# A change to a kernel

A Trainium2 kernel in raw Bass. Each change is traced through the code before it is run; then its result is given, and at the end why.

## The inputs

From the reference program:

~~~python
kernel_name = 'mk_early_fusion_d1_tok_img1024_r4_399f87'
~~~

The reference program's inputs, by name, type and shape:

~~~text
x: float32 [64, 3, 64, 64]
txt: float32 [64, 77, 256]
L0_tok_W: float32 [768, 256]
L0_tok_b: float32 [256]
L0_tok_cls_token: float32 [1, 1, 256]
L0_attn_Wq: float32 [256, 256]
L0_attn_Wk: float32 [256, 256]
L0_attn_Wv: float32 [256, 256]
L0_attn_Wo: float32 [256, 256]
L0_attn_bo: float32 [256]
L0_ffn_Wg: float32 [8, 256]
L0_ffn_W1: float32 [8, 512, 256]
L0_ffn_W2: float32 [8, 256, 512]
L0_ffn_W3: float32 [8, 512, 256]
~~~

## The kernel

This version passes the check below. Parts that the changes do not touch are left out, as marked.

~~~python
import concourse.bass as bass
from concourse import mybir
from contextlib import ExitStack
F32 = mybir.dt.float32
BF16 = mybir.dt.bfloat16
F16 = mybir.dt.float16
I32 = mybir.dt.int32
U32 = mybir.dt.uint32
ALU = mybir.AluOpType
ACT = mybir.ActivationFunctionType
AX = mybir.AxisListType
ITEMS, CHANNELS, IMAGE = 64, 3, 64
# ... lines 13 to 17 left out
DIM = 256
ROWS = 1 + PATCHES + TEXT
HEADS, HEAD = 16, 16
EXPERTS, HIDDEN = 8, 512
# ... lines 22 to 24 left out
P = 128
CHUNKS = DIM // P
PER = 4
GROUPS = ITEMS // PER
SPAN = PER * ROWS
LOOP = 8
MASKED = -1e30
ROW = DIM + EXPERTS
# ... lines 33 to 40 left out
QK_SCALE, V_SCALE, P_SCALE = 32.0, 64.0, 4096.0
PAIRS = HEADS // 2
VCOLS = 2 * HEAD + 1
SIDE = HEADS - 1
TAG = 64
class Step:
    def __init__(self, b, turn=None, stride=LOOP):
        self.b, self.turn, self.stride = b, turn, stride
    def n(self, f):
        v = f(self.b)
        return v if self.turn is None else v + (f(self.b + self.stride) - v) * self.turn
FIRST_STEPS, LAST_STEP = 2 * LOOP, 4 * (GROUPS - 1) + 12
LOOP_TURNS = GROUPS // 2 - 3
def run_steps(eng, step):
# ... lines 55 to 59 left out
    for b in range(FIRST_STEPS + LOOP * LOOP_TURNS, LAST_STEP):
        step(Step(b))
def run_experts(eng, step):
    for e in range(2):
        step(Step(e))
    with eng.Fori(0, EXPERTS // 2 - 2) as turn:
        for e in range(2, 4):
            step(Step(e, turn, stride=2))
# ... lines 68 to 107 stand in the diff
    patch_rows = nc.dram_tensor("patch_rows", [ITEMS, PATCHES, DIM], F32).ap()
    stored = nc.dram_tensor("stored", [TOKENS, ROW], F32).ap()
    gate_rows = nc.dram_tensor("gate_rows", [EXPERTS, TOKENS], F32).ap()
    q_rows = nc.dram_tensor("q_rows", [2, DIM, SPAN], F16).ap()
    k_rows = nc.dram_tensor("k_rows", [2, DIM, SPAN], F16).ap()
    ctx = ExitStack()
    with ctx:
        def sb(name, shape, dt=F32):
            return ctx.enter_context(nc.sbuf_tensor(name, shape, dt))
        def sem(name):
            return ctx.enter_context(nc.semaphore(name))
        ident = sb("ident", [P, P])
# ... lines 120 to 140 left out
                return ap
        at = Carve()
        h = at(ITEMS, DIM, parts=ROWS)
        wq, wk, wv, wo = (at(CHUNKS, DIM) for _ in range(4))
        wgT = at(CHUNKS, EXPERTS)
        wg_rows = at(DIM, parts=EXPERTS)
# ... lines 147 to 152 stand in the diff
        K2 = [w.bitcast(F16).rearrange("p (a o t) -> p a o t", o=2, t=SPAN) for w in k2_words]
        working = at.at
        Q2 = [at(PAIRS, SPAN, dt=F16) for _ in range(2)]
        q_parts, k_parts = ([at(CHUNKS, SPAN, dt=F16) for _ in range(2)] for _ in range(2))
        xn = at(PER, DIM, parts=ROWS)
        xT = at(CHUNKS, SPAN)
        prob = [at(4, 4, ROWS, parts=ROWS) for _ in range(2)]
        probT = [at(4, 4, ROWS, dt=F16, parts=ROWS) for _ in range(2)]
        unnormed = at(HEADS, VCOLS, parts=ROWS)
        summed = at(HEADS, HEAD, parts=ROWS)
        attn = at(DIM, parts=ROWS)
        attn_nT = at(CHUNKS, ROWS)
        xn2 = [at(PER, ROW, parts=ROWS) for _ in range(2)]
        x2T = at(CHUNKS, SPAN)
        gate_sb = [at(SPAN, parts=EXPERTS) for _ in range(2)]
        top = at(4, 4, parts=ROWS)
        recip = at(HEADS, parts=ROWS)
# ... lines 170 to 176 left out
        pt.at = working
# ... lines 178 to 187 left out
        low, high, middle, count = (rt(1) for _ in range(4))
# ... lines 189 to 216 left out
        S = ctx.enter_context(nc.psum_tensor("S", [P, 4, 512], F32))
        R = [ctx.enter_context(nc.psum_tensor(f"R{i}", [P, 512], F32)) for i in range(2)]
        B6 = ctx.enter_context(nc.psum_tensor("B6", [P, 512], F32))
        B7 = ctx.enter_context(nc.psum_tensor("B7", [P, 512], F32))
        (s_weights, s_patchw, s_text, s_rows_in) = map(sem, ("s_weights", "s_patchw", "s_text", "s_rows_in"))
        s_images = [sem(f"s_images{i}") for i in range(2)]
        s_columns = sem("s_columns")
        s_build, s_const = sem("s_build"), sem("s_const")
        s_patch, s_patch_sb = sem("s_patch"), sem("s_patch_sb")
        s_patch_out = [sem(f"s_patch_out{i}") for i in range(2)]
        s_wgT, s_wgT_sb = sem("s_wgT"), sem("s_wgT_sb")
        s_ring = sem("s_ring")
        s_free = [sem(f"s_free{i}") for i in range(2)]
# ... lines 230 to 237 stand in the diff
        s_pow = [sem(f"s_pow{i}") for i in range(2)]
        s_rstd = [sem(f"s_rstd{i}") for i in range(2)]
        s_normed = [sem(f"s_normed{i}") for i in range(2)]
        s_bias, s_h_out = sem("s_bias"), sem("s_h_out")
        s_stored = [sem(f"s_stored{i}") for i in range(2)]
        s_gate_out = [sem(f"s_gate_out{i}") for i in range(2)]
        s_sc, s_consts2, s_build2 = map(sem, ("s_sc", "s_consts2", "s_build2"))
        s_dve, s_rowtop, s_abs, s_pe, s_count, s_total, s_expd = map(
            sem, ("s_dve", "s_rowtop", "s_abs", "s_pe", "s_count", "s_total", "s_expd"))
        s_slots, s_slotT, s_slotT_sb = map(sem, ("s_slots", "s_slotT", "s_slotT_sb"))
        s_match, s_onehot, s_list, s_number, s_index = map(
            sem, ("s_match", "s_onehot", "s_list", "s_number", "s_index"))
        s_raw = [sem(f"s_raw{i}") for i in range(2)]
        s_xg = [sem(f"s_xg{i}") for i in range(2)]
        s_ering, s_emoved = sem("s_ering"), sem("s_emoved")
        s_hidden, s_silu, s_hT = map(sem, ("s_hidden", "s_silu", "s_hT"))
        s_wexp, s_tokw, s_y, s_y_sb = map(sem, ("s_wexp", "s_tokw", "s_y", "s_y_sb"))
        s_added = [sem(f"s_added{i}") for i in range(2)]
        block = ctx.enter_context(nc.Block())
# ... lines 257 to 269 stand in the diff
            counts = [k if isinstance(k, int) else eng.to_reg(k) for k in n]
            eng.wait_ge(s_const, 1)
            return counts
        def tile_rows(t):
            return P if t < TILES - 1 else LAST
        @block.sync
        def _(sp):
            xv = x.rearrange("b c (g i) w -> b g c (i w)", g=GRID)
            for t in range(2):
                for c in range(CHANNELS):
                    sp.dma_start(images[t][:, c, :], xv[32 * t:32 * (t + 1), :, c, :]).then_inc(s_images[t], 16)
                if t == 0:
                    sp.dma_start(tokw, tok_W.rearrange("(k p) e -> p k e", p=P)).then_inc(s_patchw, 16)
# ... lines 283 to 295 left out
            for u in range(UNITS):
                t, j = divmod(u, GRID)
                sp.wait_ge(s_patch_sb, u + 1)
                sp.dma_start(by_row[P * t:P * (t + 1), j, :], patch_sb[u % 2]
                             ).then_inc(s_patch_out[u % 2], 16)
            for i in range(2):
                sp.wait_ge(s_patch_out[i], 16 * UNITS // 2)
            sp.dma_start(h[1:1 + PATCHES, :, :], patch_rows.rearrange("b n e -> n b e")).then_inc(s_rows_in, 16)
            def restack(kind, s, which, gpar, first=False):
                parts, rows = (q_parts, q_rows) if kind == "q" else (k_parts, k_rows)
                s_out, s_in, reads = (s_q_out, s_q_in, 4) if kind == "q" else (s_k_out, s_k_in, 8)
                for i in range(2):
                    wait_moved(sp, kind, s, which, i)
                if which(s.b) > 0:
                    sp.wait_ge(s_in, s.n(lambda b: 16 * reads * which(b)))
                for i in range(2):
# ... lines 312 to 318 stand in the diff
                            p0 = 64 * other + 32 * mine
                            sp.dma_start(Q2[gpar][p0:p0 + 32],
                                         rows[mine].rearrange("(a p) t -> p a t", p=32)).then_inc(s_in, 16)
                        else:
                            for o in range(2):
                                p0 = 64 * mine + 32 * other + 16 * o
                                sp.dma_start(K2[gpar][p0:p0 + 16, :, o, :],
# ... lines 326 to 333 stand in the diff
                g, k = divmod(b, PER)
                if k == 2 and 0 <= g - 1 < GROUPS:
                    rows = bass.ds(s.n(lambda b: b - 2 - PER), PER)
                    sp.wait_ge(s_res, s.n(lambda b: b - 2))
                    sp.dma_start(out.rearrange("b s c -> s b c")[:, rows, :], h[:, rows, :]).then_inc(s_h_out, 16)
                if k == 3 and 0 <= g - 2 < GROUPS:
                    par = g % 2
                    wait_moved(sp, "gate", s, lambda b: b // PER - 2)
                    sp.dma_start(gate_rows[:, bass.ds(s.n(lambda b: (b // PER - 2) * SPAN), SPAN)], gate_sb[par]
                                 ).then_inc(s_gate_out[par], 16)
                    wait_moved(sp, "gateT", s, lambda b: b // PER - 2)
                    sp.dma_start(stored.rearrange("(b s) c -> s b c", s=ROWS)[
                        :, bass.ds(s.n(lambda b: b - 3 - 2 * PER), PER), :], xn2[par]).then_inc(s_stored[par], 16)
# ... lines 347 to 355 left out
            sp.dma_start(sc, gate_rows.rearrange("e (g t) -> (e g) t", g=SEGS)).then_inc(s_sc, 16)
            def load_expert(s):
                par = s.b % 2
                if s.b >= 0:
                    sp.wait_ge(s_ering, s.n(lambda e: ering(e - 1, XG_TILES + W_TILES)))
                e = s.n(lambda e: e + 2)
                sp.dma_start(w1_raw[par], W1.rearrange("e (m p) c -> p e m c", p=P)[:, e]).then_inc(s_raw[par], 16)
                sp.dma_start(w3_raw[par], W3.rearrange("e (m p) c -> p e m c", p=P)[:, e]).then_inc(s_raw[par], 16)
                sp.dma_start(w2_raw[par], W2.rearrange("e (m p) c -> p e m c", p=P)[:, e]).then_inc(s_raw[par], 16)
            load_expert(Step(-2))
            load_expert(Step(-1))
            with sp.Fori(0, EXPERTS // 2 - 1) as turn:
                for e in range(2):
                    load_expert(Step(e, turn, stride=2))
            for i in range(2):
                sp.wait_ge(s_added[i], 16 * TILES * EXPERTS // 2)
        @block.gpsimd
        def _(pool):
# ... lines 374 to 379 stand in the diff
                      allow_small_or_imprecise_dtypes=True).then_inc(s_build, 1)
            pool.wait_ge(s_build, 1)
            pool.affine_select(out=ident[:, :], in_=ident[:, :], compare_op=ALU.not_equal, fill=1.0, base=0,
                               pattern=[[-1, P]], channel_multiplier=1)
            pool.affine_select(out=mask, in_=mask, compare_op=ALU.is_ge, fill=MASKED, base=0,
                               pattern=[[0, 4], [-1, ROWS]], channel_multiplier=1)
# ... lines 386 to 389 left out
            pool.tensor_copy(ident_b[:, :], ident[:, :]).then_inc(s_const, 1)
            def power(norm, count):
                pool.wait_ge(s_var[norm], count)
                pool.tensor_tensor(rstd[norm], spread[norm], minus_half, ALU.pow).then_inc(s_pow[norm], 1)
                pool.wait_ge(s_pow[norm], count)
                pool.tensor_tensor(shift[norm], minus_mean[norm], rstd[norm], ALU.mult).then_inc(s_rstd[norm], 1)
            def add_bias(g, count):
                pool.wait_ge(s_normed[0], count)
                rows = h[:, bass.ds(g * PER, PER), :]
                pool.tensor_tensor(rows, rows, bo_rep.unsqueeze(1).to_broadcast([ROWS, PER, DIM]), ALU.add
                                   ).then_inc(s_bias, 1)
            pool.wait_ge(s_weights, 16 * 6)
            for g in range(2):
                power(0, g + 1)
                add_bias(g, g + 1)
            def step(s):
# ... lines 406 to 415 stand in the diff
                                       recip.unsqueeze(2).to_broadcast([ROWS, HEADS, HEAD]), ALU.mult
                                       ).then_inc(s_norm, 1)
                if b % PER == 1 and b // PER + 2 < GROUPS:
                    power(0, s.n(lambda b: b // PER + 3))
                    add_bias(s.n(lambda b: b // PER + 2), s.n(lambda b: b // PER + 3))
                if b % PER == 2 and 0 <= b // PER - 1 < GROUPS:
# ... lines 422 to 482 left out
        def _(act):
            def move(dst, src, bank):
                act.activation(dst, src, ACT.Copy).then_inc(s_free[bank], 1)
            def high(dst, src, scale):
                act.activation(dst, src, ACT.Copy, scale=scale).then_inc(s_high, 1)
            for u in range(UNITS):
                if u >= 2:
                    act.wait_ge(s_patch, u - 1)
                act.wait_ge(s_ring, 2 * u + 1)
                move(patchT[u % 2][:, 0:4, :], R[0][:, :].rearrange("p (k n) -> p k n", k=4), 0)
# ... lines 493 to 526 stand in the diff
                    last = act.activation(dst[:, i, 0:DIM], h[:, g * PER + i, :], ACT.Identity,
                                          bias=shift[norm][:, i:i + 1], scale=rstd[norm][:, i:i + 1])
# ... lines 529 to 542 stand in the diff
                         .rearrange("p (j t) -> p j t", j=4), P_SCALE)
                if 1 <= b <= ITEMS:
                    if b > 1:
# ... lines 546 to 555 stand in the diff
                    act.wait_ge(s_pv, s.n(lambda b: b))
                    if b > 1:
                        act.wait_ge(s_norm, s.n(lambda b: b - 1))
# ... lines 559 to 570 stand in the diff
                if b % PER == 2 and 0 <= b // PER - 1 < GROUPS:
                    par = (b // PER - 1) % 2
# ... lines 573 to 584 stand in the diff
            def emove(i, dst, src):
                act.activation(dst, src, ACT.Copy).then_inc(s_emoved, 1)
            def weights(s, first):
                par = (s.b + 1) % 2
                for i in range(W_TILES):
                    act.wait_ge(s_ering, s.n(lambda e: ering(e, XG_TILES + i + 1)))
                    src = R[ering(s.b, XG_TILES + i) % 2]
                    if i < 4:
                        dst = (w1T if i < 2 else w3T)[par][:, i % 2, :]
# ... lines 594 to 598 left out
            def expert(s):
# ... lines 600 to 621 left out
                for t in range(TILES):
                    n = tile_rows(t)
                    act.wait_ge(s_y, s.n(lambda e: TILES * e + t + 1))
                    act.activation(y[par][0:n, t, :], (B6, B7)[t % 2][0:n, 0:DIM], ACT.Identity,
                                   scale=token_w[par][0:n, t:t + 1]).then_inc(s_y_sb, 1)
            run_experts(act, expert)
        @block.vector
        def _(dve):
# ... lines 630 to 646 left out
            def norm_stats(norm, g, count, later=True):
                for i in range(PER):
                    last = dve.bn_stats(stats[norm][:, i, :], h[:, g * PER + i, :])
                last.then_inc(s_stats[norm], 1)
                before, count = in_register(dve, [count - 1, count])
                dve.wait_ge(s_stats[norm], count)
                if later:
                    dve.wait_ge(s_normed[norm], before)
                for i in range(PER):
                    last = dve.bn_aggr(mean_var[norm][:, i, :], stats[norm][:, i, :])
                last.then_inc(s_aggr[norm], 1)
                dve.wait_ge(s_aggr[norm], count)
                dve.tensor_scalar(minus_mean[norm], mean_var[norm][:, :, 0], -1.0, None, ALU.mult)
# ... lines 660 to 726 stand in the diff
                chain[0] += 1
                ins.then_inc(s_dve, 1)
                dve.wait_ge(s_dve, chain[0])
            dve.wait_ge(s_sc, 16)
            dve.wait_ge(s_consts2, 1)
            dve.tensor_reduce(row_top, sc, AX.X, ALU.max).then_inc(s_rowtop, 1)
            dve.tensor_reduce(abs_top, sc, AX.X, ALU.max, apply_absolute_value=True).then_inc(s_rowtop, 1)
# ... lines 734 to 840 left out
        def _(pe):
            def ring_free(kind, s, which, i):
                pe.wait_ge(s_free[ring_tile(kind, which(s.b), i)[0]],
                           s.n(lambda b: ring_tile(kind, which(b), i)[1] - 1))
# ... lines 845 to 874 left out
            for c in range(CHUNKS):
                last = pe.transpose(B6[:, c * EXPERTS:(c + 1) * EXPERTS], wg_rows[:, c * P:(c + 1) * P],
                                    ident[0:EXPERTS, 0:EXPERTS])
            last.then_inc(s_wgT, 1)
            def also_moved(kind, s, which, next_bank):
# ... lines 880 to 945 stand in the diff
                    gpar, item = b // PER % 2, b % PER
# ... lines 947 to 964 stand in the diff
                    for j in range(4):
                        last = pe.transpose(dst[0:ROWS, ROWS * j:ROWS * (j + 1)],
                                            prob[(b - 1) % 2][:, r, j, :], ident[0:ROWS, 0:ROWS])
                    last.then_inc(s_ring, 1)
                def outputs(r):
                    wait_moved(pe, "probsT", s, lambda b: b - 1, r)
                    gpar, item = (b - 1) // PER % 2, (b - 1) % PER
                    for j in range(4):
                        head = 4 * r + j
                        dst = B7[0:ROWS, 0:VCOLS] if head == SIDE else \
                            B6[0:ROWS, VCOLS * head:VCOLS * (head + 1)]
                        for part in range(2):
                            last = pe.matmul(dst, probT[part][:, r, j, :], v[gpar][:, item, head, :],
                                             start=(part == 0), stop=(part == 1), skip_group_check=True)
                    if r == 3:
                        last.then_inc(s_pv, 1)
                if 1 <= b <= ITEMS:
# ... lines 982 to 1020 stand in the diff
            pe.wait_ge(s_consts2, 1)
            pe.wait_ge(s_dve, 1)
            pe.matmul(B7[:, DIM:DIM + EXPERTS], all_ones[0:1, :], top_row[0:1, :], start=True, stop=True
                      ).then_inc(s_pe, 1)
            with pe.Fori(0, BISECTIONS) as turn:
                pe.wait_ge(s_count, turn + 1)
# ... lines 1027 to 1031 left out
            pe.matmul(B7[:, DIM:DIM + EXPERTS], all_ones, own_sums, start=True, stop=True).then_inc(s_total, 1)
# ... lines 1033 to 1051 left out
            def weights(s):
                par = (s.b + 1) % 2
                pe.wait_ge(s_raw[par], s.n(lambda e: 48 * ((e + 1) // 2 + 1)))
                for i in range(W_TILES):
                    dst = ering_tile(s, XG_TILES + i)
# ... lines 1057 to 1067 left out
            def expert(s):
                par = s.b % 2
                pe.wait_ge(s_xg[par], s.n(lambda e: 16 * TILES * (e // 2 + 1)))
                for i in range(XG_TILES):
                    dst = ering_tile(s, i)
# ... lines 1073 to 1127 left out
~~~

## The check

Each version is built for the chip and then run in the instruction-level simulator with its race detector on. The run must end, and the outputs must be finite and agree with the reference within bounds. A version can fail by a data race, a semaphore race, a deadlock, NaN or inf, wrong values, a read of memory that it has not written, or a refusal by the build. The simulator fills memory that was never written with NaN and refuses most reads of bytes that still belong to an earlier tile.

## Change 1, to the kernel above

~~~diff
--- before.py
+++ after.py
@@ -68,40 +68,28 @@
     for e in range(EXPERTS - 2, EXPERTS):
         step(Step(e))
 SPLIT = ("probsT", "q", "k", "v")
+def pieces(b, lot):
+    g, k = divmod(b, PER)
+    kinds = ([("k", g + 1, lot)], [("v", g + 1, lot)],
+             [("gate", g - 2, 0)] if lot else [("xT", g + 2, 0), ("xT", g + 2, 1)],
+             [("q", g + 2, 1), ("x2T", g - 1, 0), ("x2T", g - 1, 1)] if lot else
+             [("gateT", g - 2, 0), ("q", g + 2, 0)])[k]
+    return [t for t in kinds if 0 <= t[1] < GROUPS]
 def ring_tiles(b):
-    g, k = divmod(b, PER)
-    tiles = []
-    if 1 <= b <= ITEMS:
-        tiles += [("probsT", b - 1)] * 4
-    if k == 0 and g + 1 < GROUPS:
-        tiles += [("k", g + 1)] * 2
-    if k == 1 and g + 1 < GROUPS:
-        tiles += [("v", g + 1)] * 2
-    if k == 2:
-        if g + 2 < GROUPS:
-            tiles += [("xT", g + 2)] * 2
-        if 0 <= g - 2 < GROUPS:
-            tiles += [("gate", g - 2)]
-    if k == 3:
-        if 0 <= g - 2 < GROUPS:
-            tiles += [("gateT", g - 2)]
-        if g + 2 < GROUPS:
-            tiles += [("q", g + 2)] * 2
-        if 0 <= g - 1 < GROUPS:
-            tiles += [("x2T", g - 1)] * 2
-    if 2 <= b < ITEMS + 2:
-        tiles += [("attnT", b - 2)]
-    return tiles
+    probs = [("probsT", b - 1, r) for r in range(4)] if 1 <= b <= ITEMS else []
+    attn = [("attnT", b - 2, 0)] if 2 <= b < ITEMS + 2 else []
+    return attn + probs[0:2] + pieces(b, 0) + probs[2:4] + pieces(b, 1)
 UNITS = 2 * GRID
-FIRST_PIECES = (("xT", 0), ("q", 0), ("k", 0), ("v", 0), ("xT", 1), ("q", 1))
+FIRST_PIECES = [(_kind, _g, _i) for _kind, _g in (("xT", 0), ("q", 0), ("k", 0), ("v", 0), ("xT", 1), ("q", 1))
+                for _i in range(2)]
 RING_AT = {}
 SPLIT_AT = {}
 _n, _m = 2 * UNITS, 0
-for _t in [_t for _t in FIRST_PIECES for _ in range(2)] + [_t for _b in range(LAST_STEP) for _t in ring_tiles(_b)]:
-    RING_AT.setdefault(_t, _n)
+for _t in FIRST_PIECES + [_t for _b in range(LAST_STEP) for _t in ring_tiles(_b)]:
+    RING_AT[_t] = _n
     _n += 1
     if _t[0] in SPLIT:
-        SPLIT_AT.setdefault(_t, _m)
+        SPLIT_AT[_t] = _m
         _m += 1
 def build(nc, x, txt, tok_W, tok_b, cls_token, Wq, Wk, Wv, Wo, bo, Wg, W1, W2, W3, out):
     out_rows = out.rearrange("b s c -> (b s) c")
@@ -147,6 +135,7 @@
         bo_rep = at(DIM, parts=ROWS)
         mask = at(4, ROWS, dt=BF16, parts=ROWS)
         minus_half = at(PER, parts=ROWS)
+        minus_one = at(HEADS, parts=ROWS)
         v = [at(PER, HEADS, VCOLS, dt=F16, parts=ROWS) for _ in range(2)]
         K2_WORDS = PAIRS * 2 * SPAN // 2
         k2_words = [at(K2_WORDS) for _ in range(2)]
@@ -230,8 +219,8 @@
         s_high = sem("s_high")
         s_q_out, s_q_in, s_k_out, s_k_in = map(sem, ("s_q_out", "s_q_in", "s_k_out", "s_k_in"))
         s_scores, s_max, s_sub, s_exp = map(sem, ("s_scores", "s_max", "s_sub", "s_exp"))
-        s_pv, s_unnormed, s_recip, s_summed, s_norm, s_proj, s_res = map(
-            sem, ("s_pv", "s_unnormed", "s_recip", "s_summed", "s_norm", "s_proj", "s_res"))
+        s_pv, s_unnormed, s_summed, s_norm, s_proj, s_res = map(
+            sem, ("s_pv", "s_unnormed", "s_summed", "s_norm", "s_proj", "s_res"))
         s_stats = [sem(f"s_stats{i}") for i in range(2)]
         s_aggr = [sem(f"s_aggr{i}") for i in range(2)]
         s_var = [sem(f"s_var{i}") for i in range(2)]
@@ -257,13 +246,13 @@
         XG_TILES, W_TILES = TILES // 2, 6
         EXPERT_TILES = XG_TILES + W_TILES
         def ring_tile(kind, which, i=0):
-            n = RING_AT[(kind, which)] + i
+            n = RING_AT[(kind, which, i)]
             return n % 2, n // 2 + 1
         def wait_moved(eng, kind, s, which, i=0):
             eng.wait_ge(s_free[ring_tile(kind, which(s.b), i)[0]],
                         s.n(lambda b: ring_tile(kind, which(b), i)[1]))
         def filled(kind, which, i=0):
-            return RING_AT[(kind, which)] + i + 1
+            return RING_AT[(kind, which, i)] + 1
         def ering(e, i):
             return W_TILES + e * EXPERT_TILES + i
         def in_register(eng, n):
@@ -312,7 +301,7 @@
                     sp.dma_start(rows[i].rearrange("(c p) t -> p c t", p=P), parts[i]).then_inc(s_out, 16)
                 sp.wait_ge(s_out, s.n(lambda b: 32 * (which(b) + 1)))
                 if which(s.b) >= 2:
-                    sp.wait_ge(s_scores, s.n(lambda b: PER * (which(b) - 1)))
+                    sp.wait_ge(s_scores, s.n(lambda b: 4 * PER * (which(b) - 1)))
                 for mine in range(2):
                     for other in range(2):
                         if kind == "q":
@@ -326,8 +315,8 @@
                                              rows[mine].rearrange("(a o p) t -> o p a t", o=2, p=16)[o]
                                              ).then_inc(s_in, 16)
             sp.wait_ge(s_const, 1)
-            for kind, which in FIRST_PIECES:
-                if kind in ("q", "k"):
+            for kind, which, i in FIRST_PIECES:
+                if kind in ("q", "k") and i == 1:
                     restack(kind, Step(0), lambda b: which, which % 2)
             def step(s):
                 b = s.b
@@ -374,6 +363,7 @@
             pool.memset(ident[:, :], 0.0)
             pool.memset(mask, 0.0)
             pool.memset(minus_half, -0.5)
+            pool.memset(minus_one, -1.0)
             for i in range(2):
                 pool.memset(k2_words[i], 0.0)
             pool.iota(iota_f[:, :], pattern=[[1, P]], base=0, channel_multiplier=0,
@@ -406,10 +396,9 @@
                 b = s.b
                 if 2 <= b < ITEMS + 2:
                     pool.wait_ge(s_unnormed, s.n(lambda b: b - 1))
-                    pool.tensor_tensor(summed, unnormed[:, :, 0:HEAD], unnormed[:, :, HEAD:2 * HEAD], ALU.add
-                                       ).then_inc(s_summed, 1)
+                    pool.tensor_tensor(summed, unnormed[:, :, 0:HEAD], unnormed[:, :, HEAD:2 * HEAD], ALU.add)
+                    pool.tensor_tensor(recip, unnormed[:, :, VCOLS - 1], minus_one, ALU.pow).then_inc(s_summed, 1)
                     pool.wait_ge(s_summed, s.n(lambda b: b - 1))
-                    pool.wait_ge(s_recip, s.n(lambda b: b - 1))
                     if b > 2:
                         pool.wait_ge(s_ring, s.n(lambda b: filled("attnT", b - 3)))
                     pool.tensor_tensor(attn.rearrange("p (h d) -> p h d", d=HEAD), summed,
@@ -493,34 +482,27 @@
                 act.wait_ge(s_ring, 2 * u + 2)
                 move(patchT[u % 2][:, 4:6, :], R[1][:, 0:2 * P].rearrange("p (k n) -> p k n", k=2), 1)
             act.wait_ge(s_const, 1)
-            def piece(kind, s, which, gpar):
-                def tile(i):
-                    act.wait_ge(s_ring, s.n(lambda b: filled(kind, which(b), i)))
-                    return R[ring_tile(kind, which(s.b), i)[0]]
-                def bank(i):
-                    return ring_tile(kind, which(s.b), i)[0]
+            def piece(kind, s, which, gpar, i):
+                bank = ring_tile(kind, which(s.b), i)[0]
+                if kind in ("q", "k") and i == 0 and which(s.b) > 0:
+                    act.wait_ge(s_q_out if kind == "q" else s_k_out, s.n(lambda b: 32 * which(b)))
+                if kind == "gate" and which(s.b) >= 2:
+                    act.wait_ge(s_gate_out[gpar], s.n(lambda b: 16 * (which(b) // 2)))
+                act.wait_ge(s_ring, s.n(lambda b: filled(kind, which(b), i)))
                 if kind == "xT":
-                    for i in range(2):
-                        move(xT[:, i, :], tile(i)[:, 0:SPAN], bank(i))
+                    move(xT[:, i, :], R[bank][:, 0:SPAN], bank)
                 if kind in ("q", "k"):
-                    if which(s.b) > 0:
-                        act.wait_ge(s_q_out if kind == "q" else s_k_out, s.n(lambda b: 32 * which(b)))
-                    for i in range(2):
-                        high((q_parts if kind == "q" else k_parts)[0][:, i, :], tile(i)[:, 0:SPAN], QK_SCALE)
+                    high((q_parts if kind == "q" else k_parts)[0][:, i, :], R[bank][:, 0:SPAN], QK_SCALE)
                 if kind == "v":
-                    for i in range(2):
-                        high(v[gpar][:, 2 * i:2 * i + 2, :, 0:HEAD],
-                             tile(i)[0:ROWS, :].rearrange("p (i h d) -> p i h d", i=2, d=HEAD), V_SCALE)
+                    high(v[gpar][:, 2 * i:2 * i + 2, :, 0:HEAD],
+                         R[bank][0:ROWS, :].rearrange("p (i h d) -> p i h d", i=2, d=HEAD), V_SCALE)
                 if kind == "x2T":
-                    for i in range(2):
-                        move(x2T[:, i, :], tile(i)[:, 0:SPAN], bank(i))
+                    move(x2T[:, i, :], R[bank][:, 0:SPAN], bank)
                 if kind == "gate":
-                    if which(s.b) >= 2:
-                        act.wait_ge(s_gate_out[gpar], s.n(lambda b: 16 * (which(b) // 2)))
-                    move(gate_sb[gpar], tile(0)[0:EXPERTS, 0:SPAN], bank(0))
+                    move(gate_sb[gpar], R[bank][0:EXPERTS, 0:SPAN], bank)
                 if kind == "gateT":
                     move(xn2[gpar][:, :, DIM:ROW],
-                         tile(0)[0:ROWS, 0:PER * EXPERTS].rearrange("p (i e) -> p i e", i=PER), bank(0))
+                         R[bank][0:ROWS, 0:PER * EXPERTS].rearrange("p (i e) -> p i e", i=PER), bank)
             def norm_rows(norm, g, dst, count):
                 act.wait_ge(s_rstd[norm], count)
                 for i in range(PER):
@@ -529,14 +511,23 @@
                 last.then_inc(s_normed[norm], 1)
             act.wait_ge(s_text, 16 * 9)
             act.wait_ge(s_rows_in, 16)
-            for kind, which in FIRST_PIECES:
-                if kind == "xT":
+            for kind, which, i in FIRST_PIECES:
+                if kind == "xT" and i == 0:
                     if which > 0:
                         act.wait_ge(s_ring, filled("xT", 0, 1))
                     norm_rows(0, which, xn, which + 1)
-                piece(kind, Step(0), lambda b: which, which % 2)
+                piece(kind, Step(0), lambda b: which, which % 2, i)
+            def lot(s, n):
+                for kind, which, i in pieces(s.b, n):
+                    piece(kind, s, lambda b, lag=which - s.b // PER: b // PER + lag, which % 2, i)
             def step(s):
                 b = s.b
+                if 2 <= b < ITEMS + 2:
+                    if b > 2:
+                        act.wait_ge(s_proj, s.n(lambda b: b - 2))
+                    act.wait_ge(s_ring, s.n(lambda b: filled("attnT", b - 2)))
+                    bank = ring_tile("attnT", b - 2)[0]
+                    move(attn_nT, R[bank][:, 0:2 * ROWS].rearrange("p (c t) -> p c t", c=2), bank)
                 def turned(r):
                     act.wait_ge(s_ring, s.n(lambda b: filled("probsT", b - 1, r)))
                     high(probT[0][:, r], R[ring_tile("probsT", b - 1, r)[0]][0:ROWS, 0:SPAN]
@@ -546,10 +537,7 @@
                         act.wait_ge(s_pv, s.n(lambda b: b - 1))
                     turned(0)
                     turned(1)
-                if b < ITEMS:
-                    act.wait_ge(s_sub, s.n(lambda b: b + 1))
-                    act.activation(prob[b % 2], prob[b % 2], ACT.Exp, scale=HEAD ** -0.5 / QK_SCALE ** 2
-                                   ).then_inc(s_exp, 1)
+                lot(s, 0)
                 if 1 <= b <= ITEMS:
                     turned(2)
                     turned(3)
@@ -559,12 +547,11 @@
                     act.activation(unnormed[:, 0:SIDE, :], B6[0:ROWS, 0:SIDE * VCOLS]
                                    .rearrange("p (h d) -> p h d", d=VCOLS), ACT.Copy)
                     act.activation(unnormed[:, SIDE, :], B7[0:ROWS, 0:VCOLS], ACT.Copy).then_inc(s_unnormed, 1)
-                seen = set()
-                for kind, which in ring_tiles(b):
-                    if kind not in ("probsT", "attnT") and kind not in seen:
-                        seen.add(kind)
-                        lag = which - b // PER
-                        piece(kind, s, lambda b, lag=lag: b // PER + lag, which % 2)
+                lot(s, 1)
+                if b < ITEMS:
+                    act.wait_ge(s_sub, s.n(lambda b: 4 * b + 4))
+                    act.activation(prob[b % 2], prob[b % 2], ACT.Exp, scale=HEAD ** -0.5 / QK_SCALE ** 2
+                                   ).then_inc(s_exp, 1)
                 if b % PER == 1 and b // PER + 2 < GROUPS:
                     act.wait_ge(s_ring, s.n(lambda b: filled("xT", b // PER + 1, 1)))
                     norm_rows(0, s.n(lambda b: b // PER + 2), xn, s.n(lambda b: b // PER + 3))
@@ -573,12 +560,6 @@
                     if b // PER - 1 >= 2:
                         act.wait_ge(s_stored[par], s.n(lambda b: 16 * ((b // PER - 1) // 2)))
                     norm_rows(1, s.n(lambda b: b // PER - 1), xn2[par], s.n(lambda b: b // PER))
-                if 2 <= b < ITEMS + 2:
-                    if b > 2:
-                        act.wait_ge(s_proj, s.n(lambda b: b - 2))
-                    act.wait_ge(s_ring, s.n(lambda b: filled("attnT", b - 2)))
-                    bank = ring_tile("attnT", b - 2)[0]
-                    move(attn_nT, R[bank][:, 0:2 * ROWS].rearrange("p (c t) -> p c t", c=2), bank)
             run_steps(act, step)
             act.wait_ge(s_dve, OWN_TOP)
             act.activation(work[0], sc, ACT.Exp, bias=own_top).then_inc(s_expd, 1)
@@ -660,67 +641,71 @@
                 dve.tensor_scalar(spread[norm], mean_var[norm][:, :, 1], EPS, None, ALU.add
                                   ).then_inc(s_var[norm], 1)
             def take_low(dst, tile, parts, scale, kind, s, which, i):
-                dve.wait_ge(s_high, s.n(lambda b: SPLIT_AT[(kind, which(b))] + i + 1))
+                dve.wait_ge(s_high, s.n(lambda b: SPLIT_AT[(kind, which(b), i)] + 1))
                 dve.scalar_tensor_tensor(dst, tile, scale, parts, ALU.mult, ALU.subtract
                                          ).then_inc(s_free[ring_tile(kind, which(s.b), i)[0]], 1)
-            def piece(kind, s, which, gpar):
-                for i in range(2):
-                    tile = R[ring_tile(kind, which(s.b), i)[0]]
-                    if kind in ("q", "k"):
-                        parts = q_parts if kind == "q" else k_parts
-                        take_low(parts[1][:, i, :], tile[:, 0:SPAN], parts[0][:, i, :], QK_SCALE, kind, s, which, i)
-                    if kind == "v":
-                        items = v[gpar][:, 2 * i:2 * i + 2]
-                        take_low(items[:, :, :, HEAD:2 * HEAD],
-                            tile[0:ROWS, :].rearrange("p (i h d) -> p i h d", i=2, d=HEAD),
-                            items[:, :, :, 0:HEAD], V_SCALE, kind, s, which, i)
+            def piece(kind, s, which, gpar, i):
+                tile = R[ring_tile(kind, which(s.b), i)[0]]
+                if kind in ("q", "k"):
+                    parts = q_parts if kind == "q" else k_parts
+                    take_low(parts[1][:, i, :], tile[:, 0:SPAN], parts[0][:, i, :], QK_SCALE, kind, s, which, i)
+                if kind == "v":
+                    items = v[gpar][:, 2 * i:2 * i + 2]
+                    take_low(items[:, :, :, HEAD:2 * HEAD],
+                             tile[0:ROWS, :].rearrange("p (i h d) -> p i h d", i=2, d=HEAD),
+                             items[:, :, :, 0:HEAD], V_SCALE, kind, s, which, i)
             dve.wait_ge(s_text, 16 * 9)
             dve.wait_ge(s_rows_in, 16)
             dve.wait_ge(s_const, 1)
             for g in range(2):
                 norm_stats(0, g, g + 1, later=g > 0)
-            for kind, which in FIRST_PIECES:
-                piece(kind, Step(0), lambda b: which, which % 2)
+            for kind, which, i in FIRST_PIECES:
+                piece(kind, Step(0), lambda b: which, which % 2, i)
+            def lot(s, n):
+                for kind, which, i in pieces(s.b, n):
+                    piece(kind, s, lambda b, lag=which - s.b // PER: b // PER + lag, which % 2, i)
             def step(s):
                 b = s.b
+                def scores(r):
+                    return S[0:ROWS, r, 0:SPAN].rearrange("p (j t) -> p j t", j=4)
+                def largest(r):
+                    if b < ITEMS:
+                        dve.wait_ge(s_scores, s.n(lambda b: 4 * b + r + 1))
+                        dve.tensor_reduce(top[:, r, :], scores(r), AX.X, ALU.max).then_inc(s_max, 1)
+                def turned(r):
+                    if 1 <= b <= ITEMS:
+                        take_low(probT[1][:, r], R[ring_tile("probsT", b - 1, r)[0]][0:ROWS, 0:SPAN]
+                                 .rearrange("p (j t) -> p j t", j=4), probT[0][:, r], P_SCALE,
+                                 "probsT", s, lambda b: b - 1, r)
+                largest(0)
+                turned(0)
+                largest(1)
+                turned(1)
+                if 2 <= b < ITEMS + 2:
+                    if (b - 2) % PER == 0:
+                        dve.wait_ge(s_bias, s.n(lambda b: (b - 2) // PER + 1))
+                    dve.wait_ge(s_proj, s.n(lambda b: b - 1))
+                    row = h[:, s.n(lambda b: b - 2), :]
+                    dve.tensor_tensor(row, row, B7[0:ROWS, DIM:2 * DIM], ALU.add).then_inc(s_res, 1)
+                largest(2)
+                turned(2)
+                lot(s, 0)
+                largest(3)
+                turned(3)
                 if b < ITEMS:
-                    scores = S[0:ROWS, :, 0:SPAN].rearrange("p r (j t) -> p r j t", j=4)
-                    dve.wait_ge(s_scores, s.n(lambda b: b + 1))
-                    dve.tensor_reduce(top, scores, AX.X, ALU.max).then_inc(s_max, 1)
-                    dve.wait_ge(s_max, s.n(lambda b: b + 1))
                     if b >= 2:
                         dve.wait_ge(s_ring, s.n(lambda b: filled("probsT", b - 2, 3)))
-                    dve.tensor_tensor(prob[b % 2], scores, top.unsqueeze(3).to_broadcast([ROWS, 4, 4, ROWS]),
-                                      ALU.subtract).then_inc(s_sub, 1)
-                def turned(r):
-                    take_low(probT[1][:, r], R[ring_tile("probsT", b - 1, r)[0]][0:ROWS, 0:SPAN]
-                        .rearrange("p (j t) -> p j t", j=4), probT[0][:, r], P_SCALE, "probsT", s, lambda b: b - 1, r)
-                if 1 <= b <= ITEMS:
-                    turned(0)
-                    turned(1)
-                if 2 <= b < ITEMS + 2:
-                    dve.wait_ge(s_unnormed, s.n(lambda b: b - 1))
-                    dve.reciprocal(recip, unnormed[:, :, VCOLS - 1]).then_inc(s_recip, 1)
-                if 3 <= b < ITEMS + 3:
-                    if (b - 3) % PER == 0:
-                        dve.wait_ge(s_bias, s.n(lambda b: (b - 3) // PER + 1))
-                    dve.wait_ge(s_proj, s.n(lambda b: b - 2))
-                    row = h[:, s.n(lambda b: b - 3), :]
-                    dve.tensor_tensor(row, row, B7[0:ROWS, DIM:2 * DIM], ALU.add).then_inc(s_res, 1)
+                    for r in range(4):
+                        dve.wait_ge(s_max, s.n(lambda b: 4 * b + r + 1))
+                        dve.tensor_tensor(prob[b % 2][:, r], scores(r),
+                                          top[:, r, :].unsqueeze(2).to_broadcast([ROWS, 4, ROWS]),
+                                          ALU.subtract).then_inc(s_sub, 1)
+                lot(s, 1)
                 if b % PER == 0 and b // PER + 2 < GROUPS:
                     norm_stats(0, s.n(lambda b: b // PER + 2), s.n(lambda b: b // PER + 3))
                 if b % PER == 2 and 0 <= b // PER - 1 < GROUPS:
                     dve.wait_ge(s_res, s.n(lambda b: b // PER * PER))
                     norm_stats(1, s.n(lambda b: b // PER - 1), s.n(lambda b: b // PER), later=b // PER > 1)
-                if 1 <= b <= ITEMS:
-                    turned(2)
-                    turned(3)
-                seen = set()
-                for kind, which in ring_tiles(b):
-                    if kind in ("q", "k", "v") and kind not in seen:
-                        seen.add(kind)
-                        lag = which - b // PER
-                        piece(kind, s, lambda b, lag=lag: b // PER + lag, which % 2)
             run_steps(dve, step)
             chain = [0]
             def then(ins):
@@ -880,66 +865,53 @@
                 for i in range(2 if kind != "gate" else 1):
                     if ring_tile(kind, which(s.b), i)[0] != next_bank:
                         wait_moved(pe, kind, s, which, i)
-            def piece(kind, s, which, gpar):
-                def tile(i):
+            def piece(kind, s, which, gpar, i):
+                bank = ring_tile(kind, which(s.b), i)[0]
+                dst = R[bank]
+                if kind in ("xT", "x2T"):
+                    norm, rows = (0, xn) if kind == "xT" else (1, xn2[gpar])
+                    pe.wait_ge(s_normed[norm], s.n(lambda b: which(b) + 1))
                     ring_free(kind, s, which, i)
-                    return R[ring_tile(kind, which(s.b), i)[0]]
-                if kind == "xT":
-                    pe.wait_ge(s_normed[0], s.n(lambda b: which(b) + 1))
-                    for i in range(2):
-                        dst = tile(i)
-                        for j in range(PER):
-                            last = pe.transpose(dst[:, ROWS * j:ROWS * (j + 1)], xn[:, j, P * i:P * (i + 1)],
-                                                ident[0:ROWS, 0:ROWS])
-                        last.then_inc(s_ring, 1)
+                    for j in range(PER):
+                        last = pe.transpose(dst[:, ROWS * j:ROWS * (j + 1)], rows[:, j, P * i:P * (i + 1)],
+                                            ident[0:ROWS, 0:ROWS])
                 if kind in ("q", "k"):
                     w = wq if kind == "q" else wk
-                    also_moved("xT", s, which, ring_tile(kind, which(s.b))[0])
-                    for i in range(2):
-                        dst = tile(i)
+                    also_moved("xT", s, which, bank)
+                    ring_free(kind, s, which, i)
+                    for k in range(CHUNKS):
+                        last = pe.matmul(dst[:, 0:SPAN], w[:, k, P * i:P * (i + 1)], xT[:, k, :],
+                                         start=(k == 0), stop=(k == CHUNKS - 1))
+                if kind == "v":
+                    ring_free(kind, s, which, i)
+                    for j in range(2):
                         for k in range(CHUNKS):
-                            last = pe.matmul(dst[:, 0:SPAN], w[:, k, P * i:P * (i + 1)], xT[:, k, :],
+                            last = pe.matmul(dst[0:ROWS, DIM * j:DIM * (j + 1)],
+                                             xT[:, k, ROWS * (2 * i + j):ROWS * (2 * i + j + 1)], wv[:, k, :],
                                              start=(k == 0), stop=(k == CHUNKS - 1))
-                        last.then_inc(s_ring, 1)
-                if kind == "v":
-                    for i in range(2):
-                        dst = tile(i)
-                        for j in range(2):
-                            for k in range(CHUNKS):
-                                last = pe.matmul(dst[0:ROWS, DIM * j:DIM * (j + 1)],
-                                                 xT[:, k, ROWS * (2 * i + j):ROWS * (2 * i + j + 1)], wv[:, k, :],
-                                                 start=(k == 0), stop=(k == CHUNKS - 1))
-                        last.then_inc(s_ring, 1)
-                if kind == "x2T":
-                    pe.wait_ge(s_normed[1], s.n(lambda b: which(b) + 1))
-                    for i in range(2):
-                        dst = tile(i)
-                        for j in range(PER):
-                            last = pe.transpose(dst[:, ROWS * j:ROWS * (j + 1)],
-                                                xn2[gpar][:, j, P * i:P * (i + 1)], ident[0:ROWS, 0:ROWS])
-                        last.then_inc(s_ring, 1)
                 if kind == "gate":
-                    also_moved("x2T", s, which, ring_tile("gate", which(s.b))[0])
-                    dst = tile(0)
+                    also_moved("x2T", s, which, bank)
+                    ring_free(kind, s, which, i)
                     for k in range(CHUNKS):
                         last = pe.matmul(dst[0:EXPERTS, 0:SPAN], wgT[:, k, :], x2T[:, k, :],
                                          start=(k == 0), stop=(k == CHUNKS - 1))
-                    last.then_inc(s_ring, 1)
                 if kind == "gateT":
-                    bank = ring_tile("gateT", which(s.b))[0]
-                    assert s.turn is None or ring_tile("gate", which(s.b))[0] == bank
-                    free, = in_register(pe, [s.n(lambda b: ring_tile("gateT", which(b))[1] - 1)])
+                    router, free = in_register(pe, [s.n(lambda b: ring_tile("gate", which(b))[1]),
+                                                    s.n(lambda b: ring_tile("gateT", which(b))[1] - 1)])
+                    if ring_tile("gate", which(s.b))[0] != bank:
+                        pe.wait_ge(s_free[1 - bank], router)
                     pe.wait_ge(s_free[bank], free)
-                    also_moved("gate", s, which, bank)
-                    dst = R[bank]
                     for j in range(PER):
                         last = pe.transpose(dst[0:ROWS, EXPERTS * j:EXPERTS * (j + 1)],
                                             gate_sb[gpar][:, ROWS * j:ROWS * (j + 1)],
                                             ident[0:EXPERTS, 0:EXPERTS])
-                    last.then_inc(s_ring, 1)
-            for kind, which in FIRST_PIECES:
-                piece(kind, Step(0), lambda b: which, which % 2)
+                last.then_inc(s_ring, 1)
+            for kind, which, i in FIRST_PIECES:
+                piece(kind, Step(0), lambda b: which, which % 2, i)
             pe.wait_ge(s_wgT_sb, 1)
+            def lot(s, n):
+                for kind, which, i in pieces(s.b, n):
+                    piece(kind, s, lambda b, lag=which - s.b // PER: b // PER + lag, which % 2, i)
             def step(s):
                 b = s.b
                 if b < ITEMS:
@@ -947,18 +919,26 @@
                     if item == 0:
                         pe.wait_ge(s_q_in, s.n(lambda b: 16 * 4 * (b // PER + 1)))
                         pe.wait_ge(s_k_in, s.n(lambda b: 16 * 8 * (b // PER + 1)))
-                    if b > 0:
-                        pe.wait_ge(s_sub, s.n(lambda b: b))
                     for r in range(4):
+                        if b > 0:
+                            pe.wait_ge(s_sub, s.n(lambda b: 4 * b - 3 + r))
                         pe.matmul(S[0:ROWS, r, 0:SPAN], ident_b[0:ROWS, 0:ROWS],
                                   mask.rearrange("p j t -> p (j t)"), start=True, stop=False,
                                   skip_group_check=True)
-                    for a in range(PAIRS):
-                        last = pe.matmul(S[0:ROWS, a // 2, 2 * ROWS * (a % 2):2 * ROWS * (a % 2 + 1)],
-                                         Q2[gpar][:, a, ROWS * item:ROWS * (item + 1)],
-                                         K2[gpar][:, a, :, ROWS * item:ROWS * (item + 1)],
-                                         start=False, stop=(a % 2 == 1), skip_group_check=True)
-                    last.then_inc(s_scores, 1)
+                        for a in (2 * r, 2 * r + 1):
+                            last = pe.matmul(S[0:ROWS, r, 2 * ROWS * (a % 2):2 * ROWS * (a % 2 + 1)],
+                                             Q2[gpar][:, a, ROWS * item:ROWS * (item + 1)],
+                                             K2[gpar][:, a, :, ROWS * item:ROWS * (item + 1)],
+                                             start=False, stop=(a % 2 == 1), skip_group_check=True)
+                        last.then_inc(s_scores, 1)
+                if 2 <= b < ITEMS + 2:
+                    pe.wait_ge(s_norm, s.n(lambda b: b - 1))
+                    ring_free("attnT", s, lambda b: b - 2, 0)
+                    dst = R[ring_tile("attnT", b - 2)[0]]
+                    for c in range(CHUNKS):
+                        last = pe.transpose(dst[:, ROWS * c:ROWS * (c + 1)], attn[:, P * c:P * (c + 1)],
+                                            ident[0:ROWS, 0:ROWS])
+                    last.then_inc(s_ring, 1)
                 def turn(r):
                     ring_free("probsT", s, lambda b: b - 1, r)
                     dst = R[ring_tile("probsT", b - 1, r)[0]]
@@ -982,39 +962,27 @@
                     pe.wait_ge(s_exp, s.n(lambda b: b))
                     turn(0)
                     turn(1)
-                    if b > 1:
-                        pe.wait_ge(s_unnormed, s.n(lambda b: b - 1))
+                if 2 <= b < ITEMS + 2:
+                    wait_moved(pe, "attnT", s, lambda b: b - 2)
+                    pe.wait_ge(s_unnormed, s.n(lambda b: b - 1))
+                    if b > 2:
+                        pe.wait_ge(s_res, s.n(lambda b: b - 2))
+                    for c in range(CHUNKS):
+                        last = pe.matmul(B7[0:ROWS, DIM:2 * DIM], attn_nT[:, c, :], wo[:, c, :],
+                                         start=(c == 0), stop=(c == CHUNKS - 1))
+                    last.then_inc(s_proj, 1)
+                lot(s, 0)
+                if 1 <= b <= ITEMS:
                     outputs(0)
                     turn(2)
                     outputs(1)
                     turn(3)
                     outputs(2)
-                    if b > 2:
-                        pe.wait_ge(s_res, s.n(lambda b: b - 2))
+                lot(s, 1)
+                if 1 <= b <= ITEMS:
+                    if b > 1:
+                        pe.wait_ge(s_res, s.n(lambda b: b - 1))
                     outputs(3)
-                seen = set()
-                for kind, which in ring_tiles(b):
-                    if kind not in ("probsT", "attnT") and kind not in seen:
-                        seen.add(kind)
-                        lag = which - b // PER
-                        piece(kind, s, lambda b, lag=lag: b // PER + lag, which % 2)
-                if 2 <= b < ITEMS + 2:
-                    pe.wait_ge(s_norm, s.n(lambda b: b - 1))
-                    ring_free("attnT", s, lambda b: b - 2, 0)
-                    dst = R[ring_tile("attnT", b - 2)[0]]
-                    for c in range(CHUNKS):
-                        last = pe.transpose(dst[:, ROWS * c:ROWS * (c + 1)], attn[:, P * c:P * (c + 1)],
-                                            ident[0:ROWS, 0:ROWS])
-                    last.then_inc(s_ring, 1)
-                    wait_moved(pe, "attnT", s, lambda b: b - 2)
-                    if b <= ITEMS:
-                        pe.wait_ge(s_unnormed, s.n(lambda b: b))
-                    else:
-                        pe.wait_ge(s_res, b - 2)
-                    for c in range(CHUNKS):
-                        last = pe.matmul(B7[0:ROWS, DIM:2 * DIM], attn_nT[:, c, :], wo[:, c, :],
-                                         start=(c == 0), stop=(c == CHUNKS - 1))
-                    last.then_inc(s_proj, 1)
             run_steps(pe, step)
             pe.wait_ge(s_rowtop, 1)
             pe.transpose(B7[0:1, 0:P], row_top, ident[:, :]).then_inc(s_pe, 1)
~~~

### Trace

1. Hunks in diff order.
- 68: `pieces(b, lot)` is new. `ring_tiles` becomes attnT, probs 0-1, lot 0, probs 2-3, lot 1. `RING_AT` and `SPLIT_AT` are keyed by (kind, which, i).
- 147, 374: new SBUF tile `minus_one`, filled by the GpSimd.
- 230: `s_recip` is gone.
- 257: ring helpers take the new key.
- 312, 326: restack waits `s_scores` at 4·PER multiples and runs once per q/k pair.
- 406: GpSimd computes `recip` by pow.
- 493 to 573: ACT `piece` handles one tile; attnT move goes first, lot 0 sits between turned(1) and turned(2), lot 1 follows the `unnormed` copies, exp is later.
- 660: DVE reduces and subtracts per bank of S; the residual moves to step b.
- 880 to 982: PE scores are per bank, attnT and projection come early, the lots are interleaved with `turn` and `outputs`, `outputs(3)` comes last.

2. Ring numbering. Let B = 2·UNITS + 12 be the index after the first pieces; UNITS = 2·GRID, so B is even. Offsets from B: b=0 takes k 0-1. b=1 takes probs 2,3, v0 4, probs 5,6, v1 7. b=2 takes attnT 8, probs 9,10, xT 11,12, probs 13,14. b=3 takes attnT 15, probs 16,17, q0 18, probs 19,20, q1 21. b=4 is 22-28, b=5 is 29-35, b=6 is 36-42. b=7 takes attnT 43, probs 44,45, q0 46, probs 47,48, q1 49, x2T 50 and 51. Four steady steps take 16+4+12 = 32 tiles, so banks repeat over a loop stride of 8.

3. `minus_one` and `recip`. `pool.memset(minus_one, -1.0)` precedes the first pow on the same queue, and step 2 waits on `s_unnormed`. `summed` and `recip` are written by two consecutive GpSimd instructions with one increment on the second. Per the Trainium skill's GPSIMD engine reference, each core starts the next instruction after its own share, and completion requires all eight cores, so the second completing covers the first. All operands are SBUF, and the waited read follows. `unnormed` is rewritten by ACT only after `s_norm >= b-1`, which follows both reads. This closes.

4. S banks. PE at step b waits `s_sub >= 4b-3+r` before rewriting bank r. DVE in step b-1 brings `s_sub` to 4(b-1)+r+1 = 4b-3+r. For b=1, r=0 that is 1. `largest(r)` waits 4b+r+1, and PE has incremented exactly that after bank r. `top[:, r]` is reread only after `s_max >= 4b+r+1`. Ordered.

5. B7. Projection at step b waits `s_unnormed >= b-1` and `s_res >= b-2`, so the ACT read of head 15 and the earlier DVE read are over. `outputs(3)` waits `s_res >= b-1`, which is the residual of the same step. For b=2: projection makes `s_proj` 1, DVE makes `s_res` 1, then head 15 is written. No collision in B7. B6: `outputs(0)` follows the same `s_unnormed` wait.

6. Does DVE taking turned(2) before lot 0 jam the ring, when lot 0 was filled first? At b=1: probs 1 is 3, v0 is 4, probs 2 is 5, probs 3 is 6. Tile 5 needs tile 3 free, which turned(1) gives. Tile 6 needs v0, which DVE frees after turned(2). At b=3, q0 18 and probs 19 work the same way: 19 needs 17. At b=2 the xT tiles are moved by ACT alone. It does not jam.

7. `s_high` order. ACT issues highs in ring order: probs 0, 1, lot 0, probs 2, 3, lot 1. `SPLIT_AT` is counted in that order, so DVE waits match whichever order DVE consumes. Closed.

8. Lot 1 against `outputs(3)`. PE issues `outputs(2)`, then `lot(s, 1)`, then `outputs(3)`, whose last matmul gives `last.then_inc(s_pv, 1)`. ACT issues turned(3), then `act.wait_ge(s_pv, s.n(lambda b: b))`, the two `unnormed` copies, and only then `lot(s, 1)`. Can PE finish filling lot 1 while ACT has not moved any of it? With two banks, that holds for at most two tiles.
- b=0: k1 alone, and no s_pv wait.
- b=1: v1, offset 7, needs tile 5 (probs 2) free. ACT and DVE free it before the s_pv wait. PE reaches `outputs(3)`.
- b=2: lot 1 is `gate` with g-2 = -2, filtered out.
- b=3: q1 alone, since x2T has g-1 = -1. Offset 21 needs 19.
- b=4, 5: one tile each. b=6: gate with g-2 = -1 filtered.
- b=7: g=1, k=3, lot 1 is q(3,1), x2T(0,0), x2T(0,1): three tiles, offsets 49, 50, 51.

9. The b=7 case in full. Offset 49 needs 47 (probs 2), offset 50 needs 48 (probs 3); both are freed by turned(2) and turned(3). `s_normed[1] >= 1` was met in ACT step 6 by `norm_rows(1, ...)`, so PE fills x2T(0,0). For offset 51, `ring_free` waits on bank 1 for `ring_tile(...)[1] - 1` = B/2 + 51//2 = B/2 + 25. Bank 1 reaches B/2 + 25 only with tile 49, since its own count is B/2 + 49//2 + 1 = B/2 + 25. Tile 49 is q(3,1).

10. Who frees tile 49? DVE `take_low` for q, after `s_high` from ACT's `high(...)` in ACT `lot(s, 1)`. ACT at step 7 is before that, at `s_pv >= 7`. `s_pv` is 6 after step 6, and the seventh increment is on `outputs(3)` of step 7, which PE has queued behind the blocked x2T(0,1). PE waits on DVE, DVE on ACT, ACT on PE. Could another increment of `s_free[1]` stand in? All later tiles of bank 1 are filled after offset 51, so none.

11. Is anything met earlier? At steps 2 to 6, `s_norm`, `s_exp` and attnT chains close: ACT exp of step b-1 gives `s_exp` = b, and ACT moves attnT first in step b, before PE's `wait_moved`. Residual bookkeeping: SP at b=6 waits `s_res >= 4`, and step 5 gives 4, items 0 to 3. The restack at q(2) waits `s_scores >= 16`, the four items of group 0. These hold. The lines of SP `step` that call restack are left out and are not needed for this.

12. Weighing. The buffer and bank orders traced through the first steps close. The one fault is a wait cycle at step 7, certain on every schedule because a two-bank ring is asked to hold three unmoved tiles before `outputs(3)`. Step 7 lies in the unrolled first 16 steps, so no loop arithmetic can avoid it. The forecast is a deadlock among PE, ACT and DVE.

Verdict before the run: it deadlocks (chance of passing: 3 in 100).

### Result

The version deadlocked.

~~~text
DeadlockException: Deadlock detected!
simulate(): machine quiescent with 26 timeline(s) still parked — deadlock:
  core 0 I-1323: parked on SemWait { wait: SyncWait { sync_type: semaphore, id: 127, ant_name: Some("s_pv"), wait_mode: sem_ge_imm, wait_value: Some(7), wait_reg: None }, receive_overhead_ns: 4 }
  core 0 I-171: parked on SemWait { wait: SyncWait { sync_type: semaphore, id: 117, ant_name: Some("s_free1"), wait_mode: sem_ge_imm, wait_value: Some(39), wait_reg: None }, receive_overhead_ns: 0 }
  core 0 I-3153: parked on SemWait { wait: SyncWait { sync_type: semaphore, id: 118, ant_name: Some("s_high"), wait_mode: sem_ge_imm, wait_value: Some(48), wait_reg: None }, receive_overhead_ns: 7 }
[cut]
~~~

## Trying a fix

Steps 8 to 10 found it. In the message, cut short, `s_pv` 7 is ACT's wait, `s_free1` 39 is PE's for x2T(0,1), and `s_high` 48 DVE's for q(3,1). PE must issue `outputs(3)` before `lot(s, 1)`, matching ACT's order.

~~~diff
--- before.py
+++ after.py
@@ -979,9 +979,8 @@
                     turn(3)
                     outputs(2)
-                lot(s, 1)
-                if 1 <= b <= ITEMS:
                     if b > 1:
                         pe.wait_ge(s_res, s.n(lambda b: b - 1))
                     outputs(3)
+                lot(s, 1)
             run_steps(pe, step)
             pe.wait_ge(s_rowtop, 1)
~~~

`outputs(3)` takes no ring tile, so every ring number stays. It needs `probsT` 3 moved and `s_res` at b-1, which DVE reaches before its own lot 1. ACT then passes `s_pv`, copies, and drains lot 1; DVE frees q(3,1), and the third tile fits. B6 and B7 keep their waits. Steps from 8 on, with `gate` and `gateT`, have not yet run in this version and could hide another fault, but their counts close. Chance of passing: 86 in 100.

The patched version passed the check.

The pass confirms that the wait cycle is gone; the patched version was not run on a chip. The patch cures it with more order than needed: "PE must issue `outputs(3)` before `lot(s, 1)`" is too strong, since only the third tile had to follow. It gives up lot 1's place ahead of `outputs(3)` and keeps lot 0's. "`s_free1` 39 is PE's" is unproven: SP's `wait_moved` for q(3,1) asks that count too.

## Why change 1 failed

The deciding rule is the code's own semaphore order: a ring of two banks cannot take a third tile before the first is freed, so no signal that this freeing awaits, directly or through another engine, may be queued behind that third tile on the filling engine. A chip would hang too: the Trainium skill's page on debugging hangs lists unsatisfiable semaphore waits as a cause. Before the change every piece followed `outputs(3)`.

The trace in hindsight. The forecast of a deadlock was right, and by the true cause; steps 8 to 10 decided it. The statement in step 12 that step 7 is unrolled rests on `FIRST_STEPS` at 16 and the left-out body of `run_steps`. Step 11 left the restack calls aside as unprinted. The patched version also supports steps 3 to 7 as far as the check reaches: it keeps the `recip` pow, the per-bank S order and the interleaving of lot 0.

To carry over. When work on a small ring is moved ahead of a signal its consumer awaits before draining, count for every step the tiles to be filled ahead of the signal that are drained only after it, and compare with the slots; one step with too many is enough to block.
